# Attention value products regrouped into two bursts per batch, with sixteen transposed-probability buffers and the second-layer x2 tensor placed in y's storage

A Trainium2 kernel in raw Bass, reviewed for correctness before it was run.

## The reference

~~~python
import numpy as np
import jax
import jax.numpy as jnp
def _softmax(x, axis=-1):
    return jax.nn.softmax(x, axis=axis)
def _gelu(x):
    return jax.nn.gelu(x, approximate=True)
def _silu(x):
    return jax.nn.silu(x)
def _sigmoid(x):
    return jax.nn.sigmoid(x)
def _layernorm(x, axis=-1, eps=1e-05):
    m = jnp.mean(x, axis=axis, keepdims=True)
    v = jnp.var(x, axis=axis, keepdims=True)
    return (x - m) / jnp.sqrt(v + eps)
def _scatter_add(tgt, idx, src, axis=0):
    return tgt.at[idx].add(src)
def _segment_sum(src, seg, n):
    return jax.ops.segment_sum(src, seg, n)
kernel_name = 'mk_adj_preln_d2_adj_r2_7d0e90'
def setup_inputs(seed: int=0):
    np.random.seed(seed)
    _w = jnp.asarray
    def _rec_inputs():
        import jax
        import jax.numpy as jnp
        _gk = jax.random.key(seed)
        x = 7.22e-05 + 1 * jax.random.normal(jax.random.fold_in(_gk, 1), (16, 512, 128), jnp.float32)
        _a = jax.random.bernoulli(jax.random.fold_in(_gk, 2), 0.03125, (512, 512))
        _a = jnp.logical_or(_a, jnp.swapaxes(_a, -1, -2))
        _a = jnp.logical_or(_a, jnp.eye(512, dtype=bool))
        _af = _a.astype(jnp.float32)
        _af = _af * jax.random.uniform(jax.random.fold_in(_gk, 3), (512, 512), jnp.float32, 0.05, 0.000976562)
        adj = _af
        return (x, adj)
    x, adj = _rec_inputs()
    def _L0_gnn_setup():
        import jax, jax.numpy as jnp
        import numpy as np
        N_STEPS = 8
        SPATIAL_SCALE = 1.0
        key = jax.random.key(seed)
        ks = jax.random.split(key, 6)
        B, N, D = (32, 512, 128)
        x = jax.random.normal(ks[0], (B, N, D), dtype=jnp.float32)
        adj_mx = jax.random.uniform(ks[1], (N, N), dtype=jnp.float32) / N
        alpha_train = jnp.ones((N,), dtype=jnp.float32)
        w = jnp.eye(D, dtype=jnp.float32) + 0.01 * jax.random.normal(ks[2], (D, D), dtype=jnp.float32)
        d = jax.random.uniform(ks[3], (D,), dtype=jnp.float32)
        fc_in_w = jax.random.normal(ks[4], (D, D), dtype=jnp.float32) * (1.0 / np.sqrt(D))
        fc_in_b = jnp.zeros((D,), dtype=jnp.float32)
        return {'x': x, 'adj_mx': adj_mx, 'alpha_train': alpha_train, 'w': w, 'd': d, 'fc_in_w': fc_in_w, 'fc_in_b': fc_in_b, 'vt': 0}
    _L0_gnn_all = _L0_gnn_setup()
    _L0_gnn_in = {k: v for k, v in _L0_gnn_all.items() if k in ('alpha_train', 'w', 'd', 'fc_in_w', 'fc_in_b')}
    del _L0_gnn_all
    def _L1_gnn_setup():
        import jax, jax.numpy as jnp
        import numpy as np
        EPS_LN = 1e-05
        def _layernorm(x, g, b):
            mu = x.mean(-1, keepdims=True)
            var = ((x - mu) ** 2).mean(-1, keepdims=True)
            return (x - mu) / jnp.sqrt(var + EPS_LN) * g + b
        key = jax.random.key(seed)
        B, N, D, H = (4, 1024, 128, 4)
        hid = int(D * 2.0)
        ks = jax.random.split(key, 12)
        x = jax.random.normal(ks[0], (B, N, D), jnp.float32)
        Au = jax.random.uniform(ks[1], (N, N)) < 0.004
        A = jnp.logical_or(Au, Au.T)
        A = A.at[jnp.arange(N), jnp.arange(N)].set(False)
        Af = A.astype(jnp.float32)
        deg = Af.sum(axis=1)
        L = jnp.diag(deg) - Af
        adjacency = Af + jnp.eye(N, dtype=jnp.float32)
        s = lambda k, sh, f: jax.random.normal(k, sh, jnp.float32) * f
        sc = 1.0 / np.sqrt(D)
        Wc = s(ks[2], (D, D), sc)
        bc = jnp.zeros((D,), jnp.float32)
        Wq = s(ks[3], (D, D), sc)
        Wk = s(ks[4], (D, D), sc)
        Wv = s(ks[5], (D, D), sc)
        Wo = s(ks[6], (D, D), sc)
        bo = jnp.zeros((D,), jnp.float32)
        W1 = s(ks[7], (D, hid), sc)
        b1 = jnp.zeros((hid,), jnp.float32)
        W2 = s(ks[8], (hid, D), 1.0 / np.sqrt(hid))
        b2 = jnp.zeros((D,), jnp.float32)
        g1 = jnp.ones((D,), jnp.float32)
        be1 = jnp.zeros((D,), jnp.float32)
        g2 = jnp.ones((D,), jnp.float32)
        be2 = jnp.zeros((D,), jnp.float32)
        g3 = jnp.ones((D,), jnp.float32)
        be3 = jnp.zeros((D,), jnp.float32)
        return dict(x=x, L=L, adjacency=adjacency, Wc=Wc, bc=bc, g1=g1, be1=be1, Wq=Wq, Wk=Wk, Wv=Wv, Wo=Wo, bo=bo, g2=g2, be2=be2, W1=W1, b1=b1, W2=W2, b2=b2, g3=g3, be3=be3)
    _L1_gnn_all = _L1_gnn_setup()
    _L1_gnn_in = {k: v for k, v in _L1_gnn_all.items() if k in ('Wc', 'bc', 'g1', 'be1', 'Wq', 'Wk', 'Wv', 'Wo', 'bo', 'g2', 'be2', 'W1', 'b1', 'W2', 'b2', 'g3', 'be3')}
    del _L1_gnn_all
    return {'x': x, 'adj': adj, 'L0_gnn_alpha_train': _L0_gnn_in['alpha_train'], 'L0_gnn_w': _L0_gnn_in['w'], 'L0_gnn_d': _L0_gnn_in['d'], 'L0_gnn_fc_in_w': _L0_gnn_in['fc_in_w'], 'L0_gnn_fc_in_b': _L0_gnn_in['fc_in_b'], 'L1_gnn_Wc': _L1_gnn_in['Wc'], 'L1_gnn_bc': _L1_gnn_in['bc'], 'L1_gnn_g1': _L1_gnn_in['g1'], 'L1_gnn_be1': _L1_gnn_in['be1'], 'L1_gnn_Wq': _L1_gnn_in['Wq'], 'L1_gnn_Wk': _L1_gnn_in['Wk'], 'L1_gnn_Wv': _L1_gnn_in['Wv'], 'L1_gnn_Wo': _L1_gnn_in['Wo'], 'L1_gnn_bo': _L1_gnn_in['bo'], 'L1_gnn_g2': _L1_gnn_in['g2'], 'L1_gnn_be2': _L1_gnn_in['be2'], 'L1_gnn_W1': _L1_gnn_in['W1'], 'L1_gnn_b1': _L1_gnn_in['b1'], 'L1_gnn_W2': _L1_gnn_in['W2'], 'L1_gnn_b2': _L1_gnn_in['b2'], 'L1_gnn_g3': _L1_gnn_in['g3'], 'L1_gnn_be3': _L1_gnn_in['be3']}
def reference(x, adj, L0_gnn_alpha_train, L0_gnn_w, L0_gnn_d, L0_gnn_fc_in_w, L0_gnn_fc_in_b, L1_gnn_Wc, L1_gnn_bc, L1_gnn_g1, L1_gnn_be1, L1_gnn_Wq, L1_gnn_Wk, L1_gnn_Wv, L1_gnn_Wo, L1_gnn_bo, L1_gnn_g2, L1_gnn_be2, L1_gnn_W1, L1_gnn_b1, L1_gnn_W2, L1_gnn_b2, L1_gnn_g3, L1_gnn_be3):
    import jax
    import jax.numpy as jnp
    def _L0_gnn_ref(x, adj_mx, alpha_train, w, d, fc_in_w, fc_in_b, vt):
        import jax, jax.numpy as jnp
        import numpy as np
        N_STEPS = 8
        SPATIAL_SCALE = 1.0
        x0 = jax.lax.stop_gradient(x)
        h = jnp.einsum('bnd,ed->bne', x, fc_in_w) + fc_in_b
        alph = jax.nn.sigmoid(alpha_train)[:, None]
        d_clamped = jnp.clip(d, 0.0, 1.0)
        w_eff = w * d_clamped @ w.T
        dt = jnp.float32(SPATIAL_SCALE / N_STEPS)
        def euler_step(h, _):
            ax = jnp.einsum('nm,bmd->bnd', adj_mx, h)
            f = alph * 0.5 * (ax - h) + h @ w_eff - h + x0
            return (h + dt * f, None)
        h, _ = jax.lax.scan(euler_step, h, None, length=N_STEPS)
        return h
    def _L1_gnn_ref(x, L, adjacency, Wc, bc, g1, be1, Wq, Wk, Wv, Wo, bo, g2, be2, W1, b1, W2, b2, g3, be3):
        import jax, jax.numpy as jnp
        import numpy as np
        EPS_LN = 1e-05
        def _layernorm(x, g, b):
            mu = x.mean(-1, keepdims=True)
            var = ((x - mu) ** 2).mean(-1, keepdims=True)
            return (x - mu) / jnp.sqrt(var + EPS_LN) * g + b
        B, N, D = x.shape
        H = 4
        hd = D // H
        eig = jnp.linalg.eigvalsh(L)
        lam_max = eig[-1] + 1e-08
        L_norm = 2.0 * L / lam_max - jnp.eye(N, dtype=L.dtype)
        xp = jnp.einsum('mn,bnf->bmf', L_norm, x)
        h = xp @ Wc + bc
        h = _layernorm(h, g1, be1)
        h = jax.nn.relu(h)
        x1 = h + x
        q = (x1 @ Wq).reshape(B, N, H, hd).transpose(0, 2, 1, 3)
        k = (x1 @ Wk).reshape(B, N, H, hd).transpose(0, 2, 1, 3)
        v = (x1 @ Wv).reshape(B, N, H, hd).transpose(0, 2, 1, 3)
        scores = jnp.einsum('bhnd,bhmd->bhnm', q, k) / np.sqrt(hd).astype(np.float32)
        scores = jnp.where(adjacency[None, None] > 0, scores, jnp.float32(-1000000000.0))
        attn = jax.nn.softmax(scores, axis=-1)
        o = jnp.einsum('bhnm,bhmd->bhnd', attn, v)
        o = o.transpose(0, 2, 1, 3).reshape(B, N, D)
        o = o @ Wo + bo
        x2 = _layernorm(x1 + o, g2, be2)
        m = jax.nn.gelu(x2 @ W1 + b1, approximate=False) @ W2 + b2
        return _layernorm(x2 + m, g3, be3)
    h = jnp.maximum(_layernorm(x, axis=-1), 0.0)
    x = x + _L0_gnn_ref(h, adj, L0_gnn_alpha_train, L0_gnn_w, L0_gnn_d, L0_gnn_fc_in_w, L0_gnn_fc_in_b, 0)
    h = jnp.maximum(_layernorm(x, axis=-1), 0.0)
    x = x + _L1_gnn_ref(h, adj, adj, L1_gnn_Wc, L1_gnn_bc, L1_gnn_g1, L1_gnn_be1, L1_gnn_Wq, L1_gnn_Wk, L1_gnn_Wv, L1_gnn_Wo, L1_gnn_bo, L1_gnn_g2, L1_gnn_be2, L1_gnn_W1, L1_gnn_b1, L1_gnn_W2, L1_gnn_b2, L1_gnn_g3, L1_gnn_be3)
    return x
_drawn_inputs = setup_inputs
def setup_inputs(seed=0):
    import zlib
    import numpy as np
    out = dict(_drawn_inputs(seed))
    spreads = {'L0_gnn_alpha_train': (1.0, 0.6),
     'L0_gnn_fc_in_b': (0.0, 0.1),
     'L1_gnn_bc': (0.0, 0.1),
     'L1_gnn_g1': (1.0, 0.2),
     'L1_gnn_be1': (0.0, 0.1),
     'L1_gnn_bo': (0.0, 0.1),
     'L1_gnn_g2': (1.0, 0.2),
     'L1_gnn_be2': (0.0, 0.1),
     'L1_gnn_b1': (0.0, 0.318),
     'L1_gnn_b2': (0.0, 0.1),
     'L1_gnn_g3': (1.0, 0.2),
     'L1_gnn_be3': (0.0, 0.1)}
    factors = {}
    for name, (base, spread) in spreads.items():
        noise = np.random.default_rng([zlib.crc32(name.encode()), seed]).standard_normal(out[name].shape)
        drawn = base * np.exp(spread * noise) if base else spread * noise
        out[name] = jnp.asarray(drawn.astype(out[name].dtype))
    for name, factor in factors.items():
        out[name] = (out[name] * factor).astype(out[name].dtype)
    return out
~~~

## The kernel before

This version passed the check below.

Parts that the change does not touch are left out, as marked.

~~~python
from contextlib import ExitStack
from math import comb
import concourse.bass as bass
from concourse import mybir
F32 = mybir.dt.float32
F32R = mybir.dt.float32r
BF16 = mybir.dt.bfloat16
ALU = mybir.AluOpType
ACT = mybir.ActivationFunctionType
AX = mybir.AxisListType
BATCH, N, D = 16, 512, 128
P = 128
NT = N // P
STEPS = 8
DT = 1.0 / STEPS
HEADS = 4
HD = D // HEADS
HID = 2 * D
HT = HID // P
EPS = 1e-5
GROUP = 3
MASKED = 1e30
TINY = 1e-15
BC, G1, BE1, BO, G2, BE2, B2, G3, BE3 = range(9)
ROWS = 9
UNITS = NT * HEADS
# ... lines 27 to 37 left out
def trace_at(p, place):
    if not 0 <= p <= LAST_SQUARED or place not in TRACES[p]:
        return None
    return sum(len(rows) for rows in SQUARES[:p]) // NT + TRACES[p].index(place)
def unrolled(body, last, first=0):
    for r in range(first, last):
        body(r, r % 2, r // 2)
def within(r, low, high):
    return low <= r <= high if isinstance(r, int) else True
PAIRS = BATCH // 2
STAGED = BATCH - 2
ROW_PLACES = ("T1a", "T2a", "C0a", "C1a", "T1b", "T2b", "C0b", "C2b")
SQUARES = (ROW_PLACES,) * 5 + (ROW_PLACES[:NT],)
TRACES = (("T0a", "C3a"),) * 5 + (("T0a",),)
LAST_SQUARED = len(SQUARES) - 1
SQUARINGS = sum(len(rows) for rows in SQUARES) // NT
LAM_PAIR, KEY_PAIR = LAST_SQUARED + 1, LAST_SQUARED + 2
SV_PLACES = {"T2b": (0, 1), "C0b": (2,), "C1b": (3,)}
SHIFT = 0.45
SHIFTED = range(1, SQUARINGS - 4)
# ... lines 58 to 64 left out
def two_layers(nc, x, adj, alpha, w, d, fc_w, fc_b, Wc, bc, g1, be1, Wq, Wk, Wv, Wo, bo, g2, be2, W1, b1, W2, b2,
# ... lines 66 to 68 left out
    with ExitStack() as whole:
        def tensor(ctx, name, shape, dt=F32):
            return ctx.enter_context(nc.sbuf_tensor(name, shape, dt))
        def sem(name):
            return whole.enter_context(nc.semaphore(name))
        psum = [whole.enter_context(nc.psum_tensor(f"bank{i}", [P, N], F32)) for i in range(8)]
# ... lines 75 to 124 left out
        one.bounce = [[nc.dram_tensor(f"bounce_{n}{i}", (2, P, N), F32, kind="Internal").ap() for i in range(2)]
# ... lines 126 to 131 left out
        one.y_dram = nc.dram_tensor("y_shifted", (STAGED, P, N), F32, kind="Internal").ap()
# ... lines 133 to 258 left out
def k_product(pe, one, bank, b):
    pe.wait_ge(one.x1T_ready, b + 1)
    pe.matmul(bank[:, :], one.Wks[:, :], one.x1T[:, :], start=True, stop=True).then_inc(one.k_psum, 1)
def q_product(pe, one, bank, b):
    pe.matmul(bank[:, :], one.Wqs[:, :], one.x1T[:, :], start=True, stop=True).then_inc(one.q_psum, 1)
def v_product(pe, one, bank, b):
    for t in range(NT):
# ... lines 266 to 273 left out
def q_hi_out(act, one, bank, b, s, half):
    act.wait_ge(one.q_psum, b + 1)
    if not (isinstance(b, int) and b == 0):
        act.wait_ge(one.q_written[1 - s], 16 * (half + s))
    act.activation(one.q_parts[:, 0, :], bank[:, :], ACT.Copy, scale=-float(HD) ** -0.5).then_inc(one.q_hi_ready, 1)
def k_lo_out(dve, one, bank, b):
    dve.wait_ge(one.k_hi_ready, b + 1)
# ... lines 281 to 303 left out
def layer0(nc, whole, tensor, sem, psum, x_dram, adj, alpha, w, d, fc_w, fc_b, rows, weights, mlp, one,
           y, adjT, mask, ident, ones, exponent, two_over_lam, waited):
    dve_waited, pool_waited = waited
    with ExitStack() as ctx:
# ... lines 308 to 320 left out
        W = powers[:, 1, 0:D]
        B = one.B
        B_parts = [sb(f"B_{part}", [P, GROUP, GROUP, D], F32R) for part in ("hi", "lo")]
        U = sb("U", [P, NT, GROUP])
# ... lines 325 to 419 left out
        SQ_BANK = psum[7]
# ... lines 421 to 429 left out
        with nc.Block() as block:
            @block.sync
            def _(sp):
# ... lines 433 to 435 left out
                def load_layer1_weights():
# ... lines 437 to 444 left out
                    sp.dma_start(one.b1s[:, :], b1.rearrange("(j p) -> p j", p=P),
                                 allow_slow_non_contiguous=True).then_inc(one.mlp_loaded, 16)
                    sp.dma_start(one.b2_column[:, :], rows[B2].rearrange("(p o) -> p o", o=1),
                                 allow_slow_non_contiguous=True).then_inc(one.mlp_loaded, 16)
                def load_x(b, s, half):
                    at_least(sp, x0_ready, b - 1)
# ... lines 451 to 455 left out
                def write_shifted(b):
                    sp.wait_ge(one.y_staged, b + 1)
                    sp.dma_start(one.y_dram[b:b + 1, :, :].rearrange("b p n -> p (b n)"),
                                 y_staging[:, :, :].rearrange("p t d -> p (t d)")).then_inc(one.y_written, 16)
                for b in range(BATCH):
                    load_x(b, b % 2, b // 2)
# ... lines 462 to 540 left out
            def _(pe):
# ... lines 542 to 554 left out
                def power(k):
                    pe.wait_ge(power_ready, k)
                    pe.matmul(psum[5][:, 0:D + 1], W, powers[:, k - 1, :], start=True,
                              stop=True).then_inc(power_psum, 1)
                def node_power(mt, parts, psum_sem):
                    for k in range(NT):
# ... lines 561 to 569 left out
                pe.wait_ge(wT_ready, 2)
                pe.matmul(psum[5][:, 0:D], wT[:, :], dwT[:, :], start=True, stop=True).then_inc(setup_psum, 1)
                pe.wait_ge(loaded, 16 * NT)
                for mt in range(NT):
# ... lines 574 to 599 left out
                pe.wait_ge(B_step, 1)
                pe.matmul(SQ_BANK[:, 0:1], ones[:, :], row_sum[:, :], start=True, stop=True).then_inc(setup_psum, 1)
                pe.wait_ge(U_ready, GROUP + 2)
                for k in range(NT):
# ... lines 604 to 618 left out
                def bias_part():
                    pe.wait_ge(rows_ready, 2)
                    for nt in range(NT):
                        pe.matmul(psum[nt][:, 0:GROUP * D], U_rows[:, nt * P:(nt + 1) * P], beta_rows[:, :],
                                  start=True, stop=True).then_inc(bias_psum, 1)
                pe.wait_ge(rows_ready, 1)
                def squarings(p, place):
# ... lines 626 to 628 left out
                    if q is not None:
                        cols = 3 if q in SHIFTED else 1
                        pe.wait_ge(trace_part_ready, q + 1)
                        pe.matmul(SQ_BANK[:, 0:cols], ones[:, :], trace_part[:, 0:cols], start=True,
                                  stop=True).then_inc(trace_psum, 1)
                def square(q, s, mt):
                    if mt == 0:
# ... lines 636 to 679 left out
                def early(p, place):
# ... lines 681 to 687 left out
                    if step == (-1, "C3b"):
                        pe.wait_ge(Sv_step, 2 * NT + 2)
                        pe.wait_ge(one.mlp_loaded, 16 * 4)
                        for j in range(HT):
                            pe.matmul(SQ_BANK[:, 2 + j:3 + j], one.W1s[:, j * P:(j + 1) * P], one.b2_column[:, :],
                                      start=True, stop=True)
                        pe.matmul(SQ_BANK[:, 0:2], ones[:, :], quotient[:, :], start=True,
                                  stop=True).then_inc(lam_psum, 1)
                    if step == (0, "Y0_1"):
                        pe.wait_ge(one.weights_loaded, 16 * 5)
# ... lines 698 to 726 left out
                def pair(p):
# ... lines 728 to 730 left out
                    a, b = 2 * p, 2 * p + 1
                    enters, leaves = within(p, 0, PAIRS - 1), within(p, 1, PAIRS)
                    first = p == 0
                    if enters:
                        x0_turned(a)
                        then("T0a")
                        first_power(a)
                        if first:
                            bias_rows()
                        then("T1a")
                    if leaves:
                        then("Y1")
                        pe.wait_ge(C2_lo_ready, 2 * p)
# ... lines 744 to 749 left out
                    if enters:
                        second_power(a)
                        if first:
                            bias_part()
                        then("T2a")
                    if leaves:
                        pe.wait_ge(Y1_lo_ready, 2 * p)
                        for nt in range(NT):
# ... lines 758 to 761 left out
                    if enters:
                        if first:
                            pe.wait_ge(B_lo_ready, 1)
                            pe.wait_ge(bias_ready, NT)
# ... lines 766 to 779 left out
            def _(act):
# ... lines 781 to 838 left out
                def pair(p):
                    a, b = 2 * p, 2 * p + 1
                    enters, leaves = within(p, 0, PAIRS - 1), within(p, 1, PAIRS)
                    last_pairs = p - LAM_PAIR
                    if leaves:
                        C2_hi(a - 1, 1)
                    if enters:
# ... lines 846 to 855 left out
                    if last_pairs == 1:
                        k_hi_out(act, one, SQ_BANK, 0, 0, 0)
                    if leaves:
                        Y1_hi(p, 0)
                        Y1_hi(p, 1)
# ... lines 861 to 896 left out
            def _(dve):
# ... lines 898 to 1178 left out
                def pair(p):
                    a, b = 2 * p, 2 * p + 1
                    enters, leaves = within(p, 0, PAIRS - 1), within(p, 1, PAIRS)
                    first = p == 0
                    trace_out(p, "T0a")
                    if leaves:
                        C2_lo(a - 1, 1)
                    if enters:
# ... lines 1187 to 1189 left out
                    if enters:
                        T_lo(1, a)
                    if first:
                        bias_rows_out()
                    if enters:
                        x_moments(b, 1, p)
                    if leaves:
                        Y1_sum(p, 0)
                        early(p, "k")
# ... lines 1199 to 1205 left out
                    early(p, "q")
                    if first:
                        bias_out()
                    if leaves:
                        y_out(p, 0)
                    trace_out(p, "Y0_0")
                    if enters:
                        x0_lo(b)
                    trace_parts(p, "Y0_0")
                    if leaves:
                        y_out(p, 1)
                    early(p, "y2")
# ... lines 1218 to 1241 left out
                            if nt == 1:
                                if within(p, 0, PAIRS - 2):
                                    x0_lo(a + 2)
                                early(p, "z1")
                def bias_rows_out():
                    dve.wait_ge(setup_psum, bias_turned)
                    dve.tensor_copy(beta_rows[:, :], psum[2][0:GROUP, 0:GROUP * D]).then_inc(rows_ready, 1)
                def bias_out():
                    for nt in range(NT):
                        dve.wait_ge(bias_psum, nt + 1)
                        dve.tensor_copy(bias[:, nt, :, :].rearrange("p i d -> p (i d)"), psum[nt][:, 0:GROUP * D]
                                        ).then_inc(bias_ready, 1)
                x0_lo(0)
                for mt in range(NT):
                    turned_lo(mt, P3T_parts, 2 * NT + mt + 1)
                dve.wait_ge(B_hi_ready, 1)
                dve.tensor_tensor(out=B_parts[1][:, :, :, :], in0=B[:, :, :, :],
                                  in1=B_parts[0][:, :, :, :].bitcast(F32), op=ALU.subtract).then_inc(B_lo_ready, 1)
                for p in range(PAIRS + 1):
                    pair(p)
AT_X1, AT_X1T, AT_X1T_OUT, AT_K, AT_Q, AT_K_HI, AT_Q_HI, AT_K_LO, AT_Q_LO = 1, 2, 2, 3, 4, 3, 4, 4, 5
AT_V, AT_V_OUT = 14, 14
AT_CONV, AT_CONV_OUT, AT_Z, AT_Z_OUT, AT_Z_MOMENTS, AT_Z_STD = 6, 9, 10, 11, 12, 14
AT_Y_MOMENTS, AT_H = 9, (11, 12, 13)
AT_RINV, AT_SPREAD, AT_SPREAD_OUT, AT_O, AT_PROJ, AT_Z2 = 0, 3, 4, 8, 11, 12
AT_Z2_MOMENTS, AT_Z2_STD = 3, 5
TURN_LAG = 3
VALUES_LAG = 9
VALUES_STEP = 4
DVE_COPIES = (0, 7, 11, 13, 15)
AT_TRANSPOSE, AT_PRODUCTS = ((BATCH, 6), (BATCH, 9)), ((BATCH + 1, 2), (BATCH + 1, 5))
AT_W1_HI, AT_X2T_HI = (BATCH, 4), ((BATCH, 7), (BATCH, 10), (BATCH + 1, 3), (BATCH + 1, 6))
AT_HIDDEN = ((BATCH + 1, 2), (BATCH + 1, 5))
AT_W1_LO = (BATCH, 5)
AT_X2T_LO = ((BATCH, 8), (BATCH, 11), (BATCH + 1, 3), (BATCH + 1, 8), (BATCH + 2, 3))
AT_Z3 = ((BATCH + 1, 10), (BATCH + 2, 4))
AT_L_HI, AT_L_LO = (1, 1), (1, 2)
RING = 4
TURNED = 8
STACKS = 4
def copied(by_dve, batch, unit):
    mine = [u for u in range(UNITS) if (u in DVE_COPIES) == by_dve]
    return len(mine) * batch + sum(u <= unit for u in mine)
def layer1(nc, whole, tensor, sem, psum, one, out_dram, y, mask, ident, exponent, waited):
    dve_waited, pool_waited = waited
    x2 = tensor(whole, "x2", [P, BATCH * N])
    bc_all = one.bc_all
    Wos, W1s, W2s, b1s = one.Wos, one.W1s, one.W2s, one.b1s
    x2T = tuple((t[:, 0, :], t[:, 1, :]) for t in (one.q_parts, one.k_parts))
    W1_parts = tuple(one.q_stack[0][:, part, 0:HID] for part in range(2))
    gelu = ((flat(one.h[0]), flat(one.h[1])), (flat(one.z_gain), flat(one.z_norm)))
    W1_hi_ready, W1_lo_ready, x2T_psum, x2T_hi_ready, x2T_lo_ready, hid_psum, gelu_ready, mlp_psum, z3_ready = (
        sem(n) for n in ("W1_hi_ready", "W1_lo_ready", "x2T_psum", "x2T_hi_ready", "x2T_lo_ready", "hid_psum",
                         "gelu_ready", "mlp_psum", "z3_ready"))
    def x2_bank(b):
        return psum[4] if b < 2 else psum[b % 2]
    def transpose(pe, b):
        pe.wait_ge(x2_ready, b + 1)
        if b == 0:
            pe.wait_ge(q_lo_ready, BATCH)
        elif b == 2:
            pe.wait_ge(masked, UNITS * BATCH)
        elif b == 3:
            pe.wait_ge(spread_ready, BATCH)
        else:
            pe.wait_ge(x2T_lo_ready, b if b == 1 else b - 1)
        bank = x2_bank(b)
        for t in range(NT):
            last = pe.transpose(bank[:, t * P:(t + 1) * P], x2[:, b * N + t * D:b * N + (t + 1) * D], ident[:, :])
        last.then_inc(x2T_psum, 1)
    def hidden_bank(b, j):
        return psum[4 - HT * (b % 2) + j]
    def first_product(pe, b):
# ... lines 1315 to 1319 left out
        if b == 1:
            copy_wait(pe, BATCH - 1, max(u for u in range(UNITS) if u not in DVE_COPIES))
            copy_wait(pe, BATCH - 1, max(DVE_COPIES))
        for j in range(HT):
# ... lines 1324 to 1328 left out
    def second_product(pe, b):
# ... lines 1330 to 1336 left out
        for t in range(NT):
            for j in range(HT):
                last = pe.matmul(psum[6 + b % 2][:, t * D:(t + 1) * D],
                                 gelu[b % 2][j][:, t * P:(t + 1) * P], W2s[:, j, :],
                                 start=j == 0, stop=j == HT - 1, skip_group_check=True)
        last.then_inc(mlp_psum, 1)
    def mlp_products(pe, r):
# ... lines 1344 to 1373 left out
    def z3_moments(dve, b):
        dve.wait_ge(mlp_psum, b + 1)
        at_least(dve, z3_gain_ready, b - RING + 1)
        dve.tensor_tensor(out=z3[b % RING][:, :], in0=psum[6 + b % 2][:, :], in1=x2[:, b * N:(b + 1) * N],
                          op=ALU.add).then_inc(z3_ready, 1)
        dve.wait_ge(z3_ready, b + 1)
# ... lines 1380 to 1389 left out
    def finish(dve, b):
# ... lines 1391 to 1394 left out
        dve.wait_ge(z3_gain_ready, b + 1)
        if b < STAGED:
            dve.wait_ge(y_loaded[b % RING], 16 * (b // RING + 1))
        else:
            dve.wait_ge(y_be3_ready, b - STAGED + 1)
        at_least(dve, stored[b % 2], 16 * (b // 2))
        dve.tensor_tensor(out=result[b % 2][:, :, :], in0=z3_gain[:, :, :], in1=shifted_of(b)[:, :, :],
                          op=ALU.add).then_inc(result_ready, 1)
    def shifted_of(b):
        return y_be3[b % RING] if b < STAGED else (one.z, one.z_std)[b - STAGED]
    def load_shifted(sp, b):
        if b == 0:
            sp.wait_ge(one.y_written, 16 * STAGED)
            sp.wait_ge(o_psum, NT * BATCH)
        sp.dma_start(shifted_of(b)[:, :, :].rearrange("p t d -> p (t d)"),
# ... lines 1410 to 1426 left out
    with ExitStack() as ctx:
# ... lines 1428 to 1434 left out
        x1_bo = [sb(f"x1_bo{i}", [P, NT, D]) for i in range(2)]
        one.q_stack[1], one.k_stack[1] = (sb(f"{n}_stack1", [P, HEADS, N], F32R) for n in "qk")
        q_stack, k_stack, v = one.q_stack, one.k_stack, one.v
        prob = [sb(f"prob{i}", [P, N]) for i in range(RING)]
        low = sb("low", [P, TURNED])
        probT = [sb(f"probT{i}", [P, NT, P]) for i in range(TURNED)]
        row_sums = [sb(f"row_sums{i}", [P, UNITS]) for i in range(2)]
        sums_inv = sb("sums_inv", [P, UNITS])
        rinv = sb("rinv", [P, UNITS * HD])
        spread = sb("spread", [P, N])
        oT = sb("oT", [P, N])
# ... lines 1446 to 1460 left out
        proj_psum, z2_ready, c_stats, c_mv, c_pool, x2_ready = (
            sem(n) for n in ("proj_psum", "z2_ready", "c_stats", "c_mv", "c_pool", "x2_ready"))
        z3, y_be3, result, z3_gain = prob, probT[0:RING], probT[RING:RING + 2], probT[RING + 2]
        stats3, mv3 = sb("stats3", [P, NT, 6]), [sb(f"mv3{i}", [P, NT, 2]) for i in range(2)]
        ve3, mean_rstd3 = one.var_eps, one.mean_rstd
# ... lines 1466 to 1473 left out
        A_BANK, B_BANK = psum[4], psum[5]
        STACK_DMAS = 2 * STACKS * 16
# ... lines 1476 to 1479 left out
        def proj_bank(e):
            return B_BANK if e < BATCH - 1 else psum[7]
        def copy_wait(eng, batch, unit):
            by_dve = unit in DVE_COPIES
            at_least(eng, copied_dve if by_dve else copied_act, copied(by_dve, batch, unit))
        with nc.Block() as block:
            @block.sync
            def _(sp):
                unrolled(lambda b, s, half: stack(sp, one, b, s, half), BATCH, first=1)
                for b in range(RING):
                    load_shifted(sp, b)
                for b in range(BATCH):
                    sp.wait_ge(result_ready, b + 1)
                    sp.dma_start(out_dram[:, b:b + 1, :, :].rearrange("p b t d -> p (b t) d"),
                                 result[b % 2][:, :, :]).then_inc(stored[b % 2], 16)
                    if b + RING < STAGED:
                        load_shifted(sp, b + RING)
                for s in range(2):
                    sp.wait_ge(stored[s], 16 * (BATCH // 2))
            @block.gpsimd
            def _(pool):
# ... lines 1501 to 1509 left out
                def spread_inverses(b):
                    pool.wait_ge(sums_inv_ready, b + 1)
                    at_least(pool, spread_psum, b)
                    pool.sem_inc(pool_waited, 1)
                    pool.tensor_copy(rinv[:, :].rearrange("p (u d) -> p u d", d=HD),
                                     sums_inv[:, :].unsqueeze(2).broadcast_to([P, UNITS, HD])).then_inc(rinv_ready, 1)
                def add_bo(b, s):
                    pool.wait_ge(x1_ready, b + 1)
# ... lines 1518 to 1520 left out
                def round_(r, s, half):
                    enters, attends, leaves = parts(r)
                    if leaves:
                        spread_inverses(r - 2)
                    if within(r, 2, BATCH - 2):
                        split_h(r + 1, 1 - s)
                    e = r - 3
                    if within(r, 3, BATCH + 2):
# ... lines 1529 to 1535 left out
                        if e == 0:
                            pool.wait_ge(one.b2_folded, 2)
                        pool.tensor_tensor(out=x2[:, bass.ds(e * N, N)].rearrange("p (t d) -> p t d", d=D),
                                           in0=z2_gain[:, :, :], in1=all_tiles(one, BE2), op=ALU.add
                                           ).then_inc(x2_ready, 1)
# ... lines 1541 to 1548 left out
                    if r == BATCH:
                        for b in range(STAGED, BATCH):
                            shifted_y(pool, b)
                add_bo(0, 0)
                unrolled(round_, BATCH + 2, first=1)
                scales_3(pool, 0)
                round_(BATCH + 2, 0, BATCH // 2 + 1)
                for b in range(2, BATCH):
                    scales_3(pool, b)
            @block.tensor
            def _(pe):
                def scores(a, s, u, half):
                    if u == 0:
                        pe.wait_ge(stacked[s], STACK_DMAS * half)
                    at_least(pe, masked, UNITS * a + u - 1)
                    t, head = divmod(u, HEADS)
                    pe.matmul(psum[u % 2][:, :], q_stack[s][:, head, t * P:(t + 1) * P], k_stack[s][:, head, :],
                              start=True, stop=True).then_inc(scores_psum, 1)
                def turn(batch, u):
                    pe.wait_ge(exp_done, UNITS * batch + u + 1)
                    if isinstance(batch, int) and batch == 0 and u < 2:
                        pass
                    elif u < 2:
                        copy_wait(pe, batch - 1, u - 2 + UNITS)
                    else:
                        copy_wait(pe, batch, u - 2)
                    for mt in range(NT):
                        last = pe.transpose(psum[2 + u % 2][:, mt * P:(mt + 1) * P],
                                            prob[u % RING][:, mt * P:(mt + 1) * P], ident[:, :])
                    last.then_inc(turned_psum, 1)
                def values(batch, s, t, first):
                    if first == 0:
                        tile_units = range(HEADS * t, HEADS * (t + 1))
                        for by_dve in (False, True):
                            mine = [u for u in tile_units if (u in DVE_COPIES) == by_dve]
                            if mine:
                                copy_wait(pe, batch, mine[-1])
                        if t == 0:
                            pe.wait_ge(v_copied, batch + 1)
                            at_least(pe, oT_ready, batch - 1)
                            pe.wait_ge(k_lo_ready, min(batch + 2, BATCH) if isinstance(batch, int) else batch + 2)
                    for mt in range(first, first + VALUES_STEP):
                        for head in range(HEADS):
                            rows = slice(head * HD, (head + 1) * HD)
                            last = pe.matmul(psum[6 + s][rows, t * P:(t + 1) * P], v[s][:, mt, rows],
                                             probT[(HEADS * t + head) % TURNED][:, mt, :],
                                             start=mt == 0, stop=mt == NT - 1, skip_group_check=True)
                    if first + VALUES_STEP == NT:
                        last.then_inc(o_psum, 1)
                def round_(r, s, half):
                    enters, attends, leaves = parts(r)
                    a, e = r - 1, r - 2
                    for u in range(UNITS):
                        if u >= TURN_LAG and attends:
                            turn(a, u - TURN_LAG)
                        if u < TURN_LAG and leaves:
                            turn(e, u - TURN_LAG + UNITS)
                        if u + 1 < UNITS and attends:
                            scores(a, 1 - s, u + 1, half + s)
                        if u + 1 == UNITS and enters:
                            scores(r, s, 0, half + 1)
                        if u == AT_X1T and enters:
                            x1_transpose(pe, one, A_BANK, r, s)
                        if u == AT_SPREAD and leaves:
                            pe.wait_ge(rinv_ready, e + 1)
                            pe.wait_ge(v_copied, min(r, BATCH))
                            bank = spread_bank(r)
                            for t in range(NT):
                                last = pe.transpose(bank[:, t * P:(t + 1) * P], rinv[:, t * P:(t + 1) * P],
                                                    ident[:, :])
                            last.then_inc(spread_psum, 1)
                        if u == AT_K and enters:
                            at_least(pe, oT_ready, r - 2)
                            k_product(pe, one, psum[7 - s], r)
                        if u == AT_Q and enters:
                            q_product(pe, one, A_BANK, r)
                        if AT_CONV <= u < AT_CONV + NT and within(r, 2, BATCH - 2):
                            if u == AT_CONV:
                                pe.wait_ge(q_lo_ready, r + 1)
                                pe.wait_ge(h_lo_ready, r - 1)
                                pe.wait_ge(L_lo_ready, 1)
                            k = u - AT_CONV
                            for n, (h_part, L_part) in enumerate(products(h_parts, L_parts)):
                                last = pe.matmul(A_BANK[:, :], h_part[:, k, :], L_part[:, k, :],
                                                 start=k == 0 and n == 0, stop=k == NT - 1 and n == 2)
                            if k == NT - 1:
                                last.then_inc(one.conv_psum, 1)
                        if u == AT_PROJ and leaves:
                            pe.wait_ge(oT_ready, e + 1)
                            for t in range(NT):
                                last = pe.matmul(proj_bank(e)[:, t * D:(t + 1) * D], oT[:, t * P:(t + 1) * P],
                                                 Wos[:, :], start=True, stop=True)
                            last.then_inc(proj_psum, 1)
                        if u == AT_Z and within(r, 0, BATCH - 2):
                            conv_weights(pe, one, A_BANK, r + 1)
                        if u == AT_V and enters:
                            at_least(pe, z2_ready, r - 1)
                            v_product(pe, one, B_BANK, r)
                        if u % VALUES_STEP == VALUES_LAG % VALUES_STEP:
                            if u < VALUES_LAG and leaves:
                                values(e, s, *divmod(u + UNITS - VALUES_LAG, HEADS))
                            if u >= VALUES_LAG and attends:
                                values(a, 1 - s, *divmod(u - VALUES_LAG, HEADS))
                        if (r, u) in AT_TRANSPOSE:
                            transpose(pe, AT_TRANSPOSE.index((r, u)))
                        if (r, u) in AT_PRODUCTS:
                            mlp_products(pe, AT_PRODUCTS.index((r, u)))
                scores(0, 0, 0, 1)
                unrolled(round_, BATCH + 2, first=1)
                for r in range(len(AT_PRODUCTS), BATCH + 1):
                    mlp_products(pe, r)
            @block.scalar
            def _(act):
                def copy_turned(batch, u):
                    act.wait_ge(turned_psum, UNITS * batch + u + 1)
                    act.activation(probT[u % TURNED][:, :, :].rearrange("p t n -> p (t n)"), psum[2 + u % 2][:, :],
                                   ACT.Copy).then_inc(copied_act, 1)
                def round_(r, s, half):
                    enters, attends, leaves = parts(r)
                    a, e = r - 1, r - 2
                    for u in range(UNITS):
                        x = (u - TURN_LAG) % UNITS
                        if x not in DVE_COPIES:
                            if u < TURN_LAG and leaves:
                                copy_turned(e, x)
                            if u >= TURN_LAG and attends:
                                copy_turned(a, x)
                        if attends:
                            if u == 0:
                                at_least(act, sums_inv_ready, a - 1)
                            act.wait_ge(masked, UNITS * a + u + 1)
                            act.activation(prob[u % RING][:, :], prob[u % RING][:, :], ACT.Exp,
                                           bias=low[:, u % TURNED:u % TURNED + 1], scale=-1.0,
                                           accum_out=row_sums[1 - s][:, u:u + 1]).then_inc(exp_done, 1)
                        if (r, u) == AT_L_HI:
# ... lines 1684 to 1694 left out
                        if u == AT_V_OUT and enters:
                            v_out(act, one, B_BANK, r, s)
                        if u == AT_SPREAD_OUT and leaves:
                            act.wait_ge(spread_psum, e + 1)
                            at_least(act, oT_ready, e)
# ... lines 1700 to 1702 left out
                        if (r, u) == AT_W1_HI:
                            act.wait_ge(one.mlp_loaded, 16 * 4)
                            act.wait_ge(scores_psum, UNITS * (BATCH - 1))
                            act.activation(W1_parts[0], W1s[:, :], ACT.Copy).then_inc(W1_hi_ready, 1)
                        if (r, u) in AT_HIDDEN:
                            hidden_activations(act, AT_HIDDEN.index((r, u)))
                        if (r, u) in AT_X2T_HI:
                            transposed_hi(act, AT_X2T_HI.index((r, u)))
                unrolled(round_, BATCH + 2, first=1)
                for r in range(len(AT_HIDDEN), BATCH + 3):
                    if r < BATCH:
                        hidden_activations(act, r)
                    if r + 2 < BATCH:
                        transposed_hi(act, r + 2)
                    if 3 <= r < BATCH + 2:
                        standardise3(act, r - 3)
            @block.vector
            def _(dve):
                def copy_turned(batch, u):
                    dve.wait_ge(turned_psum, UNITS * batch + u + 1)
                    dve.tensor_copy(probT[u % TURNED][:, :, :].rearrange("p t n -> p (t n)"),
                                    psum[2 + u % 2][:, :]).then_inc(copied_dve, 1)
                def round_(r, s, half):
                    enters, attends, leaves = parts(r)
                    a, e = r - 1, r - 2
                    finishes = within(r, 3, BATCH + 2)
                    for u in range(UNITS):
                        if attends:
                            dve.wait_ge(scores_psum, UNITS * a + u + 1)
                            at_least(dve, turned_psum, UNITS * a + u + 1 - RING)
                            dve.sem_inc(dve_waited, 1)
                            dve.tensor_tensor_reduce(prob[u % RING][:, :], psum[u % 2][:, :],
                                                     mask[:, u // HEADS, :], 1.0, 3e38, ALU.add, ALU.min,
                                                     low[:, u % TURNED:u % TURNED + 1]).then_inc(masked, 1)
                        if (r, u) == AT_L_LO:
                            dve.wait_ge(L_hi_ready, 1)
                            dve.tensor_tensor(out=L_parts[1][:, :, :], in0=one.Lnorm[:, :, :],
                                              in1=L_parts[0][:, :, :].bitcast(F32), op=ALU.subtract).then_inc(L_lo_ready, 1)
                        x = (u - TURN_LAG) % UNITS
                        if x in DVE_COPIES:
                            if u < TURN_LAG and leaves:
                                copy_turned(e, x)
                            if u >= TURN_LAG and attends:
                                copy_turned(a, x)
                        if u == AT_X1 and enters:
                            residual(dve, one, r, s)
                        if u == AT_Y_MOMENTS and within(r, 0, BATCH - 3):
                            y_moments(dve, one, r + 2)
                        if u == AT_RINV and leaves:
                            dve.wait_ge(exp_done, UNITS * (e + 1))
                            at_least(dve, rinv_ready, e)
                            dve.reciprocal(sums_inv[:, :], row_sums[s][:, :]).then_inc(sums_inv_ready, 1)
                        if u == AT_K_LO and enters:
                            k_lo_out(dve, one, psum[7 - s], r)
                        if u == AT_Q_LO and enters:
                            q_lo_out(dve, one, A_BANK, r)
                        if u == AT_O and leaves:
                            dve.wait_ge(o_psum, NT * (e + 1))
                            dve.wait_ge(spread_ready, e + 1)
# ... lines 1762 to 1764 left out
                        if u == AT_Z_OUT and within(r, 0, BATCH - 2):
                            z_out(dve, one, A_BANK, r + 1)
                        if u == AT_Z2 and leaves:
                            dve.wait_ge(proj_psum, e + 1)
                            dve.wait_ge(x1_bo_ready, e + 1)
# ... lines 1770 to 1791 left out
                        if (r, u) in AT_Z3:
                            z3_moments(dve, AT_Z3.index((r, u)))
                unrolled(round_, BATCH + 3, first=1)
                for r in range(len(AT_Z3) + 1, BATCH):
                    if r + 2 < BATCH:
# ... lines 1797 to 1807 left out
_INS = ["x", "adj", "L0_gnn_alpha_train", "L0_gnn_w", "L0_gnn_d", "L0_gnn_fc_in_w", "L0_gnn_fc_in_b",
# ... lines 1809 to 1811 left out
def kernel(**inputs):
# ... lines 1813 to 1818 left out
    for name in _INS:
        a = _np.ascontiguousarray(inputs[name])
        arrays[f"in_{name}_dram"] = a
        args.append(nc.dram_tensor(f"in_{name}_dram", a.shape, _mybir.dt.from_np(a.dtype), kind="ExternalInput").ap())
    args.append(nc.dram_tensor("out_dram", (BATCH, N, D), _mybir.dt.float32, kind="ExternalOutput").ap())
# ... lines 1824 to 1826 left out
~~~

## The change

The value products of layer 1 are issued in two bursts per batch, tiles 0 and 1 late in the attending round and tiles 2 and 3 early in the next one, instead of one tile every four units. To keep the transposed probabilities alive that long, `probT` and `low` grow to one slot per unit. The 32 KiB tensor `x2` is dropped and its values go into `y`, whose contents are no longer needed by the time each batch's `x2` is written. A wait on `one.y_written` holds back the first layer-1 probability write until the staged copies of `y` have reached DRAM.

~~~diff
--- before.py
+++ after.py
@@ -1265,10 +1265,9 @@
 AT_Y_MOMENTS, AT_H = 9, (11, 12, 13)
 AT_RINV, AT_SPREAD, AT_SPREAD_OUT, AT_O, AT_PROJ, AT_Z2 = 0, 3, 4, 8, 11, 12
 AT_Z2_MOMENTS, AT_Z2_STD = 3, 5
 TURN_LAG = 3
-VALUES_LAG = 9
-VALUES_STEP = 4
+VALUES_AT = {13: (0, 1), 5: (2, 3)}
 DVE_COPIES = (0, 7, 11, 13, 15)
 AT_TRANSPOSE, AT_PRODUCTS = ((BATCH, 6), (BATCH, 9)), ((BATCH + 1, 2), (BATCH + 1, 5))
 AT_W1_HI, AT_X2T_HI = (BATCH, 4), ((BATCH, 7), (BATCH, 10), (BATCH + 1, 3), (BATCH + 1, 6))
 AT_HIDDEN = ((BATCH + 1, 2), (BATCH + 1, 5))
@@ -1276,16 +1275,16 @@
 AT_X2T_LO = ((BATCH, 8), (BATCH, 11), (BATCH + 1, 3), (BATCH + 1, 8), (BATCH + 2, 3))
 AT_Z3 = ((BATCH + 1, 10), (BATCH + 2, 4))
 AT_L_HI, AT_L_LO = (1, 1), (1, 2)
 RING = 4
-TURNED = 8
+TURNED = 16
 STACKS = 4
 def copied(by_dve, batch, unit):
     mine = [u for u in range(UNITS) if (u in DVE_COPIES) == by_dve]
     return len(mine) * batch + sum(u <= unit for u in mine)
 def layer1(nc, whole, tensor, sem, psum, one, out_dram, y, mask, ident, exponent, waited):
     dve_waited, pool_waited = waited
-    x2 = tensor(whole, "x2", [P, BATCH * N])
+    x2 = y
     bc_all = one.bc_all
     Wos, W1s, W2s, b1s = one.Wos, one.W1s, one.W2s, one.b1s
     x2T = tuple((t[:, 0, :], t[:, 1, :]) for t in (one.q_parts, one.k_parts))
     W1_parts = tuple(one.q_stack[0][:, part, 0:HID] for part in range(2))
@@ -1575,10 +1574,10 @@
                     for mt in range(NT):
                         last = pe.transpose(psum[2 + u % 2][:, mt * P:(mt + 1) * P],
                                             prob[u % RING][:, mt * P:(mt + 1) * P], ident[:, :])
                     last.then_inc(turned_psum, 1)
-                def values(batch, s, t, first):
-                    if first == 0:
+                def values(batch, s, tiles):
+                    for t in tiles:
                         tile_units = range(HEADS * t, HEADS * (t + 1))
                         for by_dve in (False, True):
                             mine = [u for u in tile_units if (u in DVE_COPIES) == by_dve]
                             if mine:
@@ -1586,15 +1585,15 @@
                         if t == 0:
                             pe.wait_ge(v_copied, batch + 1)
                             at_least(pe, oT_ready, batch - 1)
                             pe.wait_ge(k_lo_ready, min(batch + 2, BATCH) if isinstance(batch, int) else batch + 2)
-                    for mt in range(first, first + VALUES_STEP):
-                        for head in range(HEADS):
-                            rows = slice(head * HD, (head + 1) * HD)
-                            last = pe.matmul(psum[6 + s][rows, t * P:(t + 1) * P], v[s][:, mt, rows],
-                                             probT[(HEADS * t + head) % TURNED][:, mt, :],
-                                             start=mt == 0, stop=mt == NT - 1, skip_group_check=True)
-                    if first + VALUES_STEP == NT:
+                    for t in tiles:
+                        for mt in range(NT):
+                            for head in range(HEADS):
+                                rows = slice(head * HD, (head + 1) * HD)
+                                last = pe.matmul(psum[6 + s][rows, t * P:(t + 1) * P], v[s][:, mt, rows],
+                                                 probT[HEADS * t + head][:, mt, :],
+                                                 start=mt == 0, stop=mt == NT - 1, skip_group_check=True)
                         last.then_inc(o_psum, 1)
                 def round_(r, s, half):
                     enters, attends, leaves = parts(r)
                     a, e = r - 1, r - 2
@@ -1643,13 +1642,13 @@
                             conv_weights(pe, one, A_BANK, r + 1)
                         if u == AT_V and enters:
                             at_least(pe, z2_ready, r - 1)
                             v_product(pe, one, B_BANK, r)
-                        if u % VALUES_STEP == VALUES_LAG % VALUES_STEP:
-                            if u < VALUES_LAG and leaves:
-                                values(e, s, *divmod(u + UNITS - VALUES_LAG, HEADS))
-                            if u >= VALUES_LAG and attends:
-                                values(a, 1 - s, *divmod(u - VALUES_LAG, HEADS))
+                        if u in VALUES_AT:
+                            if 0 not in VALUES_AT[u] and leaves:
+                                values(e, s, VALUES_AT[u])
+                            if 0 in VALUES_AT[u] and attends:
+                                values(a, 1 - s, VALUES_AT[u])
                         if (r, u) in AT_TRANSPOSE:
                             transpose(pe, AT_TRANSPOSE.index((r, u)))
                         if (r, u) in AT_PRODUCTS:
                             mlp_products(pe, AT_PRODUCTS.index((r, u)))
@@ -1728,8 +1727,10 @@
                     finishes = within(r, 3, BATCH + 2)
                     for u in range(UNITS):
                         if attends:
                             dve.wait_ge(scores_psum, UNITS * a + u + 1)
+                            if (r, u) == (1, 0):
+                                dve.wait_ge(one.y_written, 16 * STAGED)
                             at_least(dve, turned_psum, UNITS * a + u + 1 - RING)
                             dve.sem_inc(dve_waited, 1)
                             dve.tensor_tensor_reduce(prob[u % RING][:, :], psum[u % 2][:, :],
                                                      mask[:, u // HEADS, :], 1.0, 3e38, ALU.add, ALU.min,
~~~

## The check

The check is the build for the chip, then a run in the instruction-level simulator with its race detector on. The run must end, and the outputs must be finite and agree with the reference within bounds. The ways it can end:

A. it passes
B. a data race: two accesses to the same memory (SBUF, PSUM or DRAM) that nothing orders, a PSUM bank conflict among them
C. a semaphore race: a wait that different increments can meet, or an increment or clear that is not ordered with a wait and can change what the wait sees
D. deadlock or hang: instructions wait on each other for ever, whether the build finds the cycle, the simulator stops, or the run times out
E. NaN or inf turns up in an output or on the way
F. wrong values: finite, but they differ from the reference by more than the check allows
G. a read of memory that was never written or still holds another tile's data, or an access out of bounds
H. the build refuses the kernel: no space, an operand or instruction that the hardware rules do not allow, or a check of the builder such as low-precision accumulation
I. the chip stops the program with an error

## The review, before the run

**probT reuse.** ACT and DVE write `probT[u % TURNED]` after `turned_psum`, and PE reads it in `values`. The copy does not wait for the earlier reader directly, so PE order must cover the reuse.
- With 16 slots, slot u of batch a+1 is written after `turn(a+1, u)`. That turn is issued at round a+2, step u+3, or for u = 13..15 at round a+3, steps 0..2.
- Batch a reads slots 0..7 at round a+1, step 13, and slots 8..15 at round a+2, step 5.
- The earliest rewrites are slot 0 at round a+2, step 3, and slot 8 at round a+2, step 11. Both follow the reads in PE order. Safe.

**Counts.** `last.then_inc(o_psum, 1)` sits inside `for t in tiles`, after the `mt` loop. That gives four increments per batch, which matches `dve.wait_ge(o_psum, NT * (e + 1))` and `sp.wait_ge(o_psum, NT * BATCH)`. Round 1 does not leave and round 17 does not attend, so each batch gets exactly its two bursts.

**Deadlock.** PE at step 13 needs copies of units 0..7, the last made by DVE at step 10. DVE by then needs scores issued at PE step 9. PE at step 5 needs copies through unit 15, made by DVE at step 2. DVE asks for `o_psum` only at step 8. In round 17, `mlp_products` 0 now precedes tile 2, but its inputs come from round 16. No cycle found.

**PSUM.** Batch a uses bank `psum[6 + a % 2]`.
- `k_product` of round r writes `psum[7 - s]`. The leaving batch uses `psum[6 + s]`, a different bank.
- The attending batch does share the K bank, and `k_lo_ready` is still waited on at tile 0.
- The earlier batch in that bank is covered by `at_least(pe, oT_ready, batch - 1)`.
- Heads occupy separate 32-partition quadrants, and one tile's group closes before the next tile's `start`. By the Trainium skill's "PSUM — Partial Sum Buffer", the clear covers the whole bank on the written quadrants, so this order keeps sums intact.

**v.** `v_out` for batch r writes `v[s]` after the product at step 14. The last reader of that buffer is batch r-2 at step 5 of the same round. Safe.

**x2 over y.** Pool writes `x2` of batch e in round e+3.
- The normalisation reads `y` of that batch by round e-1. Its result feeds x1, `x1_ready`, `z2` and then `x2`, so the data chain orders the write after the reads.
- Batches 0..13 are staged in layer 0 and saved to `y_dram`.
- Batches 14 and 15 are read by `shifted_y(pool, b)` at the end of round 16.
- The final sum uses the shifted copies, not `y`.
- The indexing assumes `y` is a float32 `[P, BATCH * N]` tensor. Its declaration is not shown.

**Layout shift.** This deserves the least trust. Without the old `x2`, layer-1 tensors may move onto other layer-0 storage, and the last `y_staging` DMA may still be reading there.
- `dve.wait_ge(one.y_written, 16 * STAGED)` precedes the first `prob` write. 224 is the total of all 14 writes, issued in layer 0, so it is reachable and unambiguous.
- `masked`, `exp_done`, the first `turn` and the batch-1 K and Q products all follow it. `prob`, `low`, `probT`, the L parts and the second stacks are therefore ordered.
- Only `add_bo(0, 0)`, writing `x1_bo[0]` on Pool, is not behind it. A race needs `y_staging` to lie exactly there.

**Space and aliases.** 32 KiB per partition is freed and 16 KiB added, plus 32 bytes for `low`. `y_be3`, `result` and `z3_gain` still use `probT[0..6]`. Their loads wait for all of `o_psum`, and the other writers follow `mlp_psum`.

**low and numerics.** Column u is rewritten one batch later, after its Exp has fed a finished transpose. The arithmetic and the accumulation order inside a tile are unchanged.

Chances: A 0.78, B 0.11, C 0.01, D 0.03, E 0.01, F 0.02, G 0.01, H 0.03, I 0.00.

Forecast: A

## The result

The version passed the check. It also gave the right result on a Trainium2 chip.

## An earlier try

An earlier version of this change failed with a data race:

~~~text
RaceCondition: Single-core race (core 0)
WRITE(prob0) without proper synchronization with prior op READ(y_staging) that updates y_written to 224, but this WRITE only waited on y_written >= 208. The prior op is SDMA packets on HWDGE queue of SP (qSPDynamicHW) engines 0,1,2,3,4,5,6,7,8,9,10,11,12,13,14,15 (#61 on engine 0).
Prior Instruction I-159 :  SP DMACopy wait:S[y_staged]>=14 out=[dt.float32@y_shifted_set+851968:[[512, 128], [1, 512]]] in=[dt.float32@y_staging_set:[[512, 128], [1, 512]]] queue=qSPDynamicHW mode=Copy oob_is_err=True cce_op=AluOpType.bypass single_packet=False ant_dge_precooked=True  update:S[y_written]+=16
Current Instruction I-11588 : DVE TENSOR_TENSOR_REDUCE_ADD_MIN out=[dt.float32@prob0_set:[[512, 128], [1, 512]], dt.float32@low_set:[[16, 128], [1, 1]]] in=[dt.float32@bank0_set:[[512, 128], [1, 512]], dt.bfloat16@mask_set:[[2048, 128], [1, 512]], 300000000000000000000000000000000000000, 1] isa_opcode=174 verify=True op_name=TENSOR_TENSOR_REDUCE_ADD_MIN rd1_en=True subdim=0 shape=CustomDveShape.TTSS imm2=0.0 row=2 perf_max=0 stateful=False 
~~~

From that version to this one:

~~~diff
--- before.py
+++ after.py
@@ -1722,18 +1722,20 @@
                     dve.tensor_copy(probT[u % TURNED][:, :, :].rearrange("p t n -> p (t n)"),
                                     psum[2 + u % 2][:, :]).then_inc(copied_dve, 1)
                 def round_(r, s, half):
                     enters, attends, leaves = parts(r)
                     a, e = r - 1, r - 2
                     finishes = within(r, 3, BATCH + 2)
                     for u in range(UNITS):
                         if attends:
                             dve.wait_ge(scores_psum, UNITS * a + u + 1)
+                            if (r, u) == (1, 0):
+                                dve.wait_ge(one.y_written, 16 * STAGED)
                             at_least(dve, turned_psum, UNITS * a + u + 1 - RING)
                             dve.sem_inc(dve_waited, 1)
                             dve.tensor_tensor_reduce(prob[u % RING][:, :], psum[u % 2][:, :],
                                                      mask[:, u // HEADS, :], 1.0, 3e38, ALU.add, ALU.min,
                                                      low[:, u % TURNED:u % TURNED + 1]).then_inc(masked, 1)
                         if (r, u) == AT_L_LO:
                             dve.wait_ge(L_hi_ready, 1)
                             dve.tensor_tensor(out=L_parts[1][:, :, :], in0=one.Lnorm[:, :, :],
                                               in1=L_parts[0][:, :, :].bitcast(F32), op=ALU.subtract).then_inc(L_lo_ready, 1)
~~~

## Why

**The y_staging bytes.** This is the one place the runs decide. The earlier try had every part of the change except one wait, and it failed on the write to `prob0`.
- The older access is the DMA from `write_shifted`. Its wait `y_staged>=14` makes it b = 13, the last of the 14 staged batches. Its output offset 851968 = 13 × 128 × 512 agrees.
- That DMA raises `y_written` to 14 × 16 = 224, while the write to `prob0` had waited only for 208 = 13 × 16.
- So the last DMA could still be reading `y_staging` when the first masked score overwrote those bytes.

The added line is `dve.wait_ge(one.y_written, 16 * STAGED)` at `(r, u) == (1, 0)`, in front of the first `tensor_tensor_reduce`. With it the check passes.

The value is the whole total of that semaphore. According to the Trainium skill's "DMA: Bandwidth & Descriptors", only the full count means all data landed, and a smaller count on a shared semaphore can be filled by a later DMA. At 224 no further `write_shifted` increment exists that could stand in for a missing one.

The arithmetic near `y_staging` did not change. Storage did: `x2 = tensor(whole, "x2", [P, BATCH * N])` went away. The likely cause is that layer 1's tensors slid onto bytes of layer 0. The addresses are not printed, but the race report shows the overlap.

**One wait for several tensors.** `masked` is raised by the instruction behind the wait. `exp_done` follows `masked`, and the first `turn` waits for `exp_done`, so the `probT` copies come later too. `add_bo(0, 0)` on Pool is not behind the wait. No race was reported for it, but whether it is kept safe by its address or by an order in the omitted lines is not settled.

**probT over sixteen slots.** `copy_turned` itself waits for `turned_psum` and for no reader of the slot, so PE order has to cover the reuse. For slots 8–15 the wait for `o_psum` at `AT_O` on DVE also comes before the rewrite.
- Tiles 0 and 1 (slots 0–7) are read at step 13 of round a+1. Slot 0 is rewritten after `turn(a+1, 0)`, at step 3 of round a+2.
- Tiles 2 and 3 (slots 8–15) are read at step 5 of round a+2. Slot 8 is rewritten after step 11 of that round.
- With eight slots and a modulo kept, unit 8 would refill slot 0 after the turn at step 11, before the read at step 13. Tile 0 would then be unprotected (not run).

**PSUM groups.** Inside a burst the order is `for t in tiles:` and then `for mt in range(NT):`, so one tile's sums close before the next `start`. Exchanging the two loops would leave two groups open in one bank and quadrant. The second `start` would clear the first group's bits, and its next product would overwrite instead of adding (not run).

**x2 in y.** Pool writes `x2` of batch e in round e+3.
- Batches 0–13 are read back from `y_dram`, through `shifted_of`.
- `shifted_y(pool, b)` for batches 14 and 15 stands at the end of round 16, while `x2` of batch 14 is written in round 17.
- The body of `shifted_y` is not printed; if it reads `y`, as its name suggests, moving it after the last round would make it read `x2` in place of `y`, with wrong output for those two batches (not run).

**Counts.** `last.then_inc(o_psum, 1)` lies inside the tile loop: two bursts of two tiles give four per batch, as `NT * (e + 1)` expects. One level further out it would give two per batch, and DVE would wait for ever at `AT_O` (not run).

## On a chip

Here the version also gave the right result on a Trainium2 chip. A simulator pass alone leaves real DMA timing open, and one good chip run does not show every timing; whether the earlier try, without the wait, would have gone wrong on a chip is not run. This rests on the stated result and the DMA skill page.

## The review in hindsight

The forecast was right, and the deciding step is the one under "Layout shift". The review asked what the freed 32 KiB does to the tensors allocated afterwards, and named the last `y_staging` DMA as the access that could still be running. It then closed the point with numbers: "224 is the total of all 14 writes". The earlier try shows exactly that pair, with 208 as the insufficient count.

The review also followed the wait outward through `masked`, `exp_done` and the first `turn`, instead of stopping at `prob`. It left one access open, `add_bo(0, 0)`, and said under what condition it would race. No race was reported there. The printed code does not show why, so leaving some weight on B was fair.

The `probT` step was also sound. It put the reads and the rewrites on the same round and step scale, which is what shows that PE order alone is enough with sixteen slots. No real flaw stands out.

## What to carry to other kernels

When a change removes or resizes a tensor, later allocations can land on bytes that an earlier phase is still using, although no line near them was edited. Look for DMAs of the earlier phase still reading or writing, and for each later writer of those bytes compare the value that is waited for before its write, by itself or through other engines, with the semaphore's final total; 208 against 224 was the whole fault in the earlier try. Wait for the full total, because a smaller count leaves the last DMA uncovered and, on a semaphore shared by several DMAs in flight, need not tell which data has landed.
